# A change to a kernel

A Trainium2 kernel in raw Bass. Each change is traced through the code before it is run; then its result is given, and at the end why.

## The inputs

From the reference program:

~~~python
kernel_name = 'mk_recurrent_d1_jaxref_r8_9545c3'
~~~

The reference program's inputs, by name, type and shape:

~~~text
L0_attn_qkv: float32 [2, 1024, 256]
L0_attn_in_proj: float32 [768, 256]
L0_attn_in_proj_bias: float32 [768]
L0_attn_out_w: float32 [256, 256]
L0_attn_out_b: float32 [256]
L0_attn_alibi_slopes: float32 [16]
L0_ffn_w_norm: float32 [256]
L0_ffn_w_router: float32 [256, 32]
L0_ffn_w_gate: float32 [32, 256, 176]
L0_ffn_w_up: float32 [32, 256, 176]
L0_ffn_w_down: float32 [32, 176, 256]
L0_ffn_sw_gate: float32 [256, 704]
L0_ffn_sw_up: float32 [256, 704]
L0_ffn_sw_down: float32 [704, 256]
L0_ffn_w_shared_gate: float32 [256, 1]
~~~

## The kernel

This version passes the check below. Parts that the changes do not touch are left out, as marked.

~~~python
from contextlib import ExitStack
import concourse.bass as bass
from concourse import mybir
F32 = mybir.dt.float32
BF16 = mybir.dt.bfloat16
I32 = mybir.dt.int32
U32 = mybir.dt.uint32
ALU = mybir.AluOpType
ACT = mybir.ActivationFunctionType
AX_X = mybir.AxisListType.X
P = 128
B, S, D = 2, 1024, 256
T = B * S
NT = T // P
NQ = S // P
KC = D // P
H = 16
DH = D // H
E, TOPK, F, CAP = 32, 4, 176, 128
FE = F // 2
FS = 704
NF = -(-FS // P)
FSZ = [min(P, FS - P * c) for c in range(NF)]
# ... lines 24 to 30 stand in the diff
SPLIT_ROWS = 6 * DH
SHIFT = SPLIT_ROWS
ROWS = SHIFT + 3 + 12
# ... lines 34 to 40 stand in the diff
def step_tile(s):
    return NQ - 1 - s
# ... lines 43 to 46 left out
def build(nc, x, in_proj, in_b, out_w, out_b, slopes, w_norm, w_router, w_gate, w_up, w_down,
          sw_gate, sw_up, sw_down, w_sg, out):
    ctx = ExitStack()
    with ctx:
        def sb(name, shape, dt=F32):
            return ctx.enter_context(nc.sbuf_tensor(name, shape, dt))
        def sem(name):
            return ctx.enter_context(nc.semaphore(name))
# ... lines 55 to 57 left out
        moe_rows = dram("moe_rows", (T + CAP, D))
# ... lines 59 to 64 left out
        XN = sb("XN", [P, NT, D])
# ... lines 66 to 69 left out
        XFT = sb("XFT", [P, KC, T])
        SH = XNT[:, :, :].rearrange("p a (t d) -> p (a t) d", d=D)
        ATTS = stf.rearrange("p (b a s) -> p b a s", b=B, a=KC)
        VS = sb("VS", [P, UNITS, NQ * DH])
# ... lines 74 to 78 left out
        INW = pbf[:, 0:1536].rearrange("p (a d) -> p a d", a=6)
        OW = pbf[:, 2048:2560].rearrange("p (a d) -> p a d", a=2)
# ... lines 81 to 116 left out
        ET = sb("ET", [P, 2, BLK])
# ... lines 118 to 120 left out
        LG = sb("LG", [P, NT, E + 1])
        V8 = sb("V8", [P, NT, 8])
        I8 = sb("I8", [P, NT, 8], U32)
        LS0 = pbf[:, 7936:8448].rearrange("p (t e) -> p t e", e=E)
        LE = pbf[:, 8448:8960].rearrange("p (t e) -> p t e", e=E)
        W4 = sb("W4", [P, NT, TOPK])
        W4E = sb("W4E", [P, NT, TOPK])
# ... lines 128 to 134 stand in the diff
        MB = sb("MB", [P, NT, E], BF16)
        MC = sb("MC", [P, NT, E], BF16)
# ... lines 137 to 140 left out
        DI = sb("DI", [P, TOPK, NT], I32)
        RWS = sb("RWS", [P, NT, TOPK, 4], I32)
        TI = sb("TI", [P, E, 4], I32)
        TABS = sb("TABS", [P, E * 4], I32)
        TS = sb("TS", [P, KC, NT])
        XS = sb("XS", [P, KC, B, NQ])
        XS2 = sb("XS2", [P, KC, B, NQ])
# ... lines 148 to 154 stand in the diff
        VH = sb("VH", [P, 2, NQ, 2 * DH])
        OEV = sb("OEV", [P, SLOTS, 2, P])
# ... lines 157 to 163 stand in the diff
        ZROW = HS[0:H, 0:2, :].rearrange("p a n -> p (a n)").bitcast(BF16)
        XFB = sb("XFB", [P, KC, BLK])
        SGB = sb("SGB", [P, 2])
        PSB = ctx.enter_context(nc.psum_tensor("PSB", [P, 8, 512], F32))
        psf = PSB[:, :, :].rearrange("p a n -> p (a n)")
# ... lines 169 to 193 left out
        router_exp = sem("router_exp")
# ... lines 195 to 209 left out
        exp1_done = sem("exp1_done")
        p2_ready = sem("p2_ready")
        exp2_done = sem("exp2_done")
        clamp_done = sem("clamp_done")
        pv_done = sem("pv_done")
# ... lines 215 to 228 stand in the diff
        idx_ready = sem("idx_ready")
        xe_loaded = [sem(f"xe_loaded{r}") for r in range(2)]
        xet_ready = sem("xet_ready")
        ye_ready = sem("ye_ready")
        moe_added = sem("moe_added")
# ... lines 234 to 236 left out
        fin_z = sem("fin_z")
        fin_e = sem("fin_e")
# ... lines 239 to 250 left out
        def hold(eng, semaphore, count):
            eng.wait_ge(semaphore, count)
            eng.sem_inc(held, 1)
        def unit(it, k, per=1, add=0):
            return it * (SLOTS * per) + (per * k + add)
        def turn(it, k, n, per=1, add=0):
            return it * (SLOTS // n * per) + (per * (k // n) + add)
        def aux(it, k, a):
            n = 1 + AUX_TASKS * k + a
            return n % 2, it * (SLOTS * AUX_TASKS // 2) + n // 2
        def aux_index(task, last):
            return task - 1 if last and task > CA else task
        def silu_index(k, task):
            return 10 * (k // SLOTS) + 3 * (k % SLOTS) + (0 if k % SLOTS == 3 else {SA: 0, GU: 1, SB: 2}[task])
        def silu(it, k, task):
            return it * 10 + silu_index(k, task)
        def aux_done(it, k, task):
            if task == CB:
                return c_rows_ready, unit(it, k, 2, 2)
            if task == CA:
                return c_rows_ready, unit(it, k, 2, 3)
            if task == TR:
                return xet_ready, unit(it, k, 1, 1)
            if task == DN:
                return ye_ready, unit(it, k, 1, 1)
            if task != GU and k % SLOTS == 3:
                return shared_out, turn(it, k, SLOTS, 2, 1 if task == SA else 2)
# ... lines 278 to 288 stand in the diff
            x_t = x.rearrange("b (t p) d -> p (b t) d", p=P)
            for g in range(4):
                sp.dma_start(XN[:, 4 * g:4 * g + 4, :], x_t[:, 4 * g:4 * g + 4, :]).then_inc(x_loaded[g], 16)
# ... lines 292 to 294 left out
            sp.dma_start(RW[:, :, 0:E], w_router.rearrange("(a p) e -> p a e", p=P)).then_inc(rw_loaded, 16)
# ... lines 296 to 306 left out
            sp.dma_start(SWD[0:FSZ[-1], NF - 1, :], sw_down[P * (NF - 1):FS, :]).then_inc(sw_loaded, 16)
# ... lines 308 to 312 left out
            for b in range(B):
                qa = q_alibi[b * H:(b + 1) * H, 3:15].rearrange("h (p r) s -> h p r s", r=4)
                ka = k_alibi[b * H:(b + 1) * H, 3:15].rearrange("h (p r) s -> h p r s", r=4)
                for dst, r, src in ((qa, 0, None), (qa, 2, None), (ka, 1, None), (ka, 3, None),
# ... lines 317 to 319 left out
                    sp.dma_start(dst[:, :, r, :], source).then_inc(alibi_stored, 16)
# ... lines 321 to 325 left out
            sp.dma_start(moe_rows[0:T].rearrange("(t p) d -> p t d", p=P), XN[:, :, :]).then_inc(moe_started, 16)
            sp.dma_start(moe_rows[T:T + CAP], XN[:, 0, :]).then_inc(moe_started, 16)
# ... lines 328 to 342 left out
            def load_unit(u_head, u, slot):
                for dst, rows in ((QS, q_parts), (KS, k_parts)):
                    one = (rows[:, bass.ds(u_head, DH), :])
                    t = dst[slot]
                    if dst is QS:
                        plan = ((0, 0), (1, 1), (2, 2), (3, 0), (4, 1), (5, 0))
                    else:
                        plan = ((0, 0), (1, 0), (2, 0), (3, 1), (4, 1), (5, 2))
                    for r, part in plan:
                        sp.dma_start(t[r * DH:(r + 1) * DH, :], one[part]).then_inc(stack_loaded[slot], 16)
                sp.dma_start(QS[slot][SHIFT:ROWS, :], q_alibi[bass.ds(u, 1)].rearrange("a r s -> (a r) s"))\
                    .then_inc(stack_loaded[slot], 16)
                sp.dma_start(KS[slot][SHIFT:ROWS, :], k_alibi[bass.ds(u, 1)].rearrange("a r s -> (a r) s"))\
                    .then_inc(stack_loaded[slot], 16)
                sp.dma_start(WG[slot][:, :, :], w_gate[bass.ds(u, 1)].rearrange("o (a p) f -> p (o a) f", p=P))\
                    .then_inc(expert_loaded[slot], 16)
                sp.dma_start(WU[slot][:, :, :], w_up[bass.ds(u, 1)].rearrange("o (a p) f -> p (o a) f", p=P))\
# ... lines 360 to 374 stand in the diff
                hold(sp, o_evacuated, unit(it, k, 1, 1))
                rows = att_rows[bass.ds(unit(it, k, DH), DH), :].rearrange("d (t q) -> d t q", q=P)
                for c in range(4):
                    sp.dma_start(rows[:, c:NQ - c:NQ - 1 - 2 * c, :], OEV[32 * c:32 * c + DH, k % SLOTS, :, :])\
# ... lines 379 to 383 left out
            for r in range(SLOTS):
                sp.wait_ge(o_stored[r], 64 * (UNITS // SLOTS + 1))
            sp.dma_start(ATTS, att_rows.rearrange("(b a p) t -> p b a t", b=B, p=P)).then_inc(fin_loaded, 16)
            sp.wait_ge(pv_done, UNITS * NQ)
            sp.dma_start(X, x_t).then_inc(fin_loaded, 16)
            sp.wait_ge(moe_added, 16 * UNITS)
            sp.dma_start(XN[:, :, :], moe_rows[0:T].rearrange("(t p) d -> p t d", p=P)).then_inc(fin_loaded, 16)
# ... lines 391 to 396 left out
        def _(pe):
# ... lines 398 to 403 left out
            for m in range(4):
                o = begin(W0 + m)
                for a in range(2):
                    for c in range(KC):
                        src = INW[:, 2 * m + a, c * P:(c + 1) * P] if m < 3 else OW[:, a, c * P:(c + 1) * P]
# ... lines 409 to 475 left out
            def pass1(it, k, s, warm):
# ... lines 477 to 479 left out
                if s == 0:
                    pe.wait_ge(stack_loaded[slot], turn(it, k + 1, SLOTS, 14 * 16, 14 * 16))
                if warm:
                    if s == 0:
                        pe.wait_ge(exp1_done, unit(it, k, NQ, 7))
                    if s == 1:
                        pe.wait_ge(exp1_done, unit(it, k, NQ, 8))
                        pe.wait_ge(exp2_done, unit(it, k, NQ))
                if s >= 2:
                    pe.wait_ge(exp1_done, unit(it, k, NQ, NQ + {2: 1, 3: 2, 4: 3, 5: 3, 6: 5, 7: 4}[s]))
# ... lines 490 to 497 left out
            def pass2(it, k, s, last):
# ... lines 499 to 501 left out
                if s == 0:
                    pe.wait_ge(c_rows_ready, unit(it, k, 2, 1))
                if s == 4:
                    pe.wait_ge(c_rows_ready, unit(it, k, 2, 2))
                    if not last:
                        pe.wait_ge(exp1_done, unit(it, k, NQ, NQ + 4))
# ... lines 508 to 514 left out
                pe.matmul(psf[:, base:base + P], IDB[:, :], MK[:, :],
                          start=False, stop=True, skip_group_check=True).then_inc(p2_ready, 1)
            def values(it, k, s):
                j = step_tile(s)
                par = k % 2
# ... lines 520 to 536 left out
                ins.then_inc(pv_done, 1)
            def aux_begin(it, k, task, last=False):
                order = [t for t in range(AUX_TASKS) if not (last and t == CA)]
                a = order.index(task)
# ... lines 541 to 547 stand in the diff
                return PSB[:, AUX + b, :], aux_ready[b]
            def c_transpose(o, ready, half, parts_count):
                pe.wait_ge(c_parts_ready, parts_count)
                for i in range(4):
                    ins = pe.transpose(o[SHIFT:SHIFT + 3, i * P // 2:(i + 1) * P // 2].bitcast(BF16),
                                       C3[:, half, i, :], IDB[:, :])
                ins.then_inc(ready, 1)
            def expert_transpose(it, k, o, ready):
                pe.wait_ge(xe_loaded[k % 2], turn(it, k, 2, 16, 16))
                for c in range(KC):
                    ins = pe.transpose(o[:, c * P:(c + 1) * P], XE[:, k % 2, c * P:(c + 1) * P], IDF[:, :])
                ins.then_inc(ready, 1)
            def expert_up(it, k, o, ready):
                slot = k % SLOTS
                pe.wait_ge(expert_loaded[slot], turn(it, k, SLOTS, 48, 48))
                pe.wait_ge(xet_ready, unit(it, k, 1, 1))
# ... lines 564 to 570 left out
            def expert_down(it, k, o, ready):
                slot = k % SLOTS
                pe.wait_ge(silu_done, silu(it, k, GU) + 1)
# ... lines 574 to 576 left out
            def shared(it, k, o, ready, which):
                slot = k % SLOTS
                if slot < 3:
                    ch = 2 * slot + which
                    m = FSZ[ch]
                    if ch == 0:
                        pe.wait_ge(block_ready, turn(it, k, SLOTS, 2, 2))
                    for n, w in enumerate((SWG, SWU)):
                        for c in range(KC):
                            ins = pe.matmul(o[0:m, n * BLK:(n + 1) * BLK], w[:, c, ch * P:ch * P + m], XFB[:, c, :],
                                            start=(c == 0), stop=(c == KC - 1))
                else:
                    if which == 0:
                        pe.wait_ge(silu_done, silu(it, k, GU))
                    for ch in range(NF):
                        m = FSZ[ch]
                        ins = pe.matmul(o[:, 0:D], HS[0:m, ch, which * P:(which + 1) * P], SWD[0:m, ch, :],
                                        start=(ch == 0), stop=(ch == NF - 1))
                ins.then_inc(ready, 1)
# ... lines 596 to 599 left out
            def phase(it, k, first, last):
                for s in range(NQ):
                    if not last:
                        pass1(it, k, s, True)
                    pass2(it, k, s, last)
                    if s >= 2:
                        values(it, k, s - 2)
# ... lines 607 to 623 stand in the diff
            values(UNITS // SLOTS - 1, SLOTS - 1, 6)
            values(UNITS // SLOTS - 1, SLOTS - 1, 7)
            pe.wait_ge(fin_loaded, 48)
            pe.wait_ge(o_evacuated, UNITS)
            pe.wait_ge(exp2_done, UNITS * NQ)
# ... lines 629 to 637 left out
        def _(act):
# ... lines 639 to 641 left out
            def evacuate(n, dst, src):
                act.activation(dst, src, ACT.Copy).then_inc(pro_free[n % 8], 1)
# ... lines 644 to 651 left out
            for t in range(NT):
                act.wait_ge(xn_ready, t + 1)
                if t >= 2:
                    act.wait_ge(ss_ready, t - 1)
                act.activation(SQJ[:, t % 2, :], XN[:, t, :], ACT.Square, accum_out=SS[:, t:t + 1])\
# ... lines 657 to 663 stand in the diff
                    evacuate(n, dst[:, :, 2 * g * P:(2 * g + 2) * P].rearrange("p c (a m) -> p a c m", a=2),
                             task(n).rearrange("p (a c m) -> p a c m", a=2, c=KC))
            for g in range(2):
                n = R0 + g
                evacuate(n, LG[:, 8 * g:8 * g + 8, :],
                         task(n).rearrange("p (t e) -> p t e", e=64)[:, :, 0:E + 1])
            def qk(b):
                for j in range(8):
# ... lines 672 to 675 left out
                    act.activation(QV[i % 3], o, ACT.Identity, bias=BQS[:, m:m + 1],
                                   scale=SCALE if m < 2 else 1.0).then_inc(pro_free[n % 8], 1)
# ... lines 678 to 684 stand in the diff
            act.activation(UL[:, :, :].rearrange("p (b h) s -> p h b s", b=B),
                           o[:, 0:4 * H].rearrange("p (h b s) -> p h b s", h=H, b=B), ACT.Copy)\
                .then_inc(pro_free[U0 % 8], 1)
            def exp1(it, k, s):
                i, par = step_tile(s), (k + 1) % 2
# ... lines 690 to 692 left out
                act.activation(sc, sc, ACT.Exp, bias=NEGM[:, par, i:i + 1],
                               accum_out=LSUM[:, par, i:i + 1]).then_inc(exp1_done, 1)
            def exp2(it, k, s):
                base = P2_BANK[s] * 512
                if s == 0 and k >= 1:
                    act.wait_ge(pv_done, unit(it, k, NQ, 1 - NQ))
# ... lines 699 to 725 stand in the diff
                    act.wait_ge(block_ready, turn(it, k, SLOTS, 2, 2))
                    dst = SH[:, t, :] if isinstance(t, int) else SH[:, bass.ds(t, 1), :].rearrange("p o d -> p (o d)")
# ... lines 728 to 756 stand in the diff
                            act.wait_ge(ye_free, unit(it, k))
                        act.activation(YE[:, k % 2, :], o[:, 0:D], ACT.Copy,
                                       scale=IDX[:, k % SLOTS, 1:2].bitcast(F32)).then_inc(ye_ready, 1)
            phases(act, phase)
# ... lines 761 to 767 stand in the diff
            def root(stats, n):
                dve.wait_ge(sqrt_ready, n)
                link(dve.reciprocal(stats[:, 2, :], stats[:, 1, :]))
                link(dve.tensor_tensor(stats[:, 3, :], stats[:, 2, :], stats[:, 2, :], ALU.mult))
                link(dve.tensor_tensor(stats[:, 4, :], stats[:, 3, :], stats[:, 0, :], ALU.mult))
                link(dve.tensor_scalar(stats[:, 3, :], stats[:, 4, :], -0.5, 1.5, ALU.mult, ALU.add))
# ... lines 774 to 787 left out
            dve.tensor_scalar(NRM[:, 0, :], MV[:, :, 1], LN_EPS, None, ALU.add).then_inc(stat_ready, 1)
# ... lines 789 to 802 left out
            for t in range(NT):
                dve.tensor_scalar(XN[:, t, :], XN[:, t, :], MV[:, t, 0:1], NRM[:, 5, t:t + 1],
                                  ALU.subtract, ALU.mult).then_inc(xn_ready, 1)
# ... lines 806 to 809 left out
            dve.tensor_scalar(NR2[:, 0, :], SS[:, :], 1.0 / D, RMS_EPS, ALU.mult, ALU.add).then_inc(stat_ready, 1)
# ... lines 811 to 813 left out
            for t in range(NT):
                dve.scalar_tensor_tensor(out=XF[:, t, :], in0=XN[:, t, :], scalar=NR2[:, 5, t:t + 1],
                                         in1=WN[:, :], op0=ALU.mult, op1=ALU.mult).then_inc(xf_ready, 1)
            for n in (R0, R0 + 1):
                dve.wait_ge(pro_free[n % 8], n // 8 + 1)
            for t in range(NT):
                dve.max(V8[:, t, :], LG[:, t, 0:E]).then_inc(dve_self, 1)
                link.n += 1
            dve.wait_ge(dve_self, link.n)
# ... lines 823 to 829 stand in the diff
                    ins.then_inc(router_shifted, 1)
                else:
# ... lines 832 to 849 left out
            def qk_split(b):
                for j in range(8):
# ... lines 852 to 857 left out
                    link(dve.tensor_tensor(QV[r], QV[r], SPL[r][:, 0, :], ALU.subtract))
                    link(dve.tensor_copy(SPL[r][:, 1, :], QV[r]))
                    dve.tensor_tensor(SPL[r][:, 2, :], QV[r], SPL[r][:, 1, :], ALU.subtract).then_inc(split_ready, 1)
            dve.wait_ge(router_exp, 3)
            link(dve.tensor_reduce(ZS[:, :], LE[:, :, :], AX_X, ALU.add))
            link(dve.reciprocal(ZR[:, :], ZS[:, :]))
# ... lines 864 to 871 stand in the diff
                .then_inc(pro_free[POS0 % 8], 1)
            dve.wait_ge(pro_free[POS0 % 8], POS0 // 8 + 1)
            link(dve.tensor_reduce(PK[:, :, :], PROD, AX_X, ALU.add))
            link(dve.tensor_scalar(BAD[:, :, :], PK[:, :, :], float(CAP), float(CAP * E), ALU.is_ge, ALU.mult))
            link(dve.scalar_tensor_tensor(out=DST[:, :, :], in0=PK[:, :, :], scalar=float(E), in1=IDXF[:, :, :],
                                          op0=ALU.mult, op1=ALU.add))
# ... lines 878 to 887 left out
            dve.tensor_scalar(XS2[:, :, :, :], XS[:, :, :, :], FLOOR, None, ALU.mult).then_inc(tsum_ready, 1)
# ... lines 889 to 902 left out
            def row_max(it, k, s):
                i, par = step_tile(s), (k + 1) % 2
# ... lines 905 to 912 left out
            def c_rows(it, k, a, half, slot):
                b, before = aux(it, k, a)
                c0 = 512 if half == 0 else 0
# ... lines 916 to 946 stand in the diff
                    return
                ch = 2 * slot + (0 if task_ == SA else 1)
                if ch == 0 and k >= SLOTS:
                    b, before = aux(it, k - 1, SB)
                    dve.wait_ge(aux_ready[b], before + 1)
                silu_up(it, k, a, task_, HS[0:FSZ[ch], ch, :], FSZ[ch])
            def evacuate_heads(it, k):
                slot = k % SLOTS
                dve.wait_ge(pv_done, unit(it, k, NQ, NQ))
                dve.wait_ge(o_stored[slot], turn(it, k, SLOTS, 64, 64))
                u = unit(it, k)
                ul = UL[:, u, :] if isinstance(u, int) else UL[:, bass.ds(u, 1), :].rearrange("p o s -> p (o s)")
                dve.tensor_tensor(OEV[:, slot, :, :], PSB[:, O_BANK, 0:2 * P].rearrange("p (t q) -> p t q", q=P),
                                  ul.unsqueeze(2).broadcast_to([P, 2, P]), ALU.add).then_inc(o_evacuated, 1)
# ... lines 961 to 964 left out
            def phase(it, k, first, last):
                ix = lambda t: aux_index(t, last)
                for s in range(NQ):
                    if not last:
# ... lines 969 to 988 stand in the diff
                        if not first:
                            dve.wait_ge(aux_ready[b], before + 1)
                        silu_up(it, k, ix(GU), GU, HE[:, :, :].rearrange("p f c -> p (f c)"), FE)
                    if s == 7:
                        shared(it, k, ix(SB), SB)
            phases(dve, phase)
# ... lines 995 to 997 left out
            dve.wait_ge(ye_ready, UNITS)
            zf = XN[:, :, :].rearrange("p t d -> p (t d)")
            shf = SH.rearrange("p t d -> p (t d)")
            ef = XFT[:, :, :].rearrange("p c n -> p (c n)")
            vf = VS[:, :, :].rearrange("p u n -> p (u n)")
            xall = pbf[:, 0:T * D // P]
# ... lines 1004 to 1022 stand in the diff
        def _(pool):
# ... lines 1024 to 1052 left out
            pool.tensor_scalar(CNT[:, :, :], CNT[:, :, :], FLOOR, None, ALU.mult).then_inc(const_ready, 1)
            pool.memset(VH[:, :, :, :], 0.0).then_inc(const_ready, 1)
            link(pool.memset(TI[:, :, :], 0))
            pool.iota(TI[:, :, 2], [[0, E]], base=T, channel_multiplier=1).then_inc(table_tile, 1)
            link(pool.memset(RWS[:, :, :, 3], 0))
            pool.iota(RWS[:, :, :, 0], [[P, NT], [0, TOPK]], base=0, channel_multiplier=1).then_inc(token_ids, 1)
            pool.iota(RWS[:, :, :, 2], [[P, NT], [0, TOPK]], base=0, channel_multiplier=1).then_inc(token_ids, 1)
            pool.memset(RWS[:, :, :, 1], 0).then_inc(token_ids, 1)
# ... lines 1061 to 1083 stand in the diff
                for kk in range(TOPK):
                    pool.indirect_dma_start(
                        out=slot_table, out_offset=bass.IndirectOffsetOnAxis(ap=DI[:, kk, t:t + 1], axis=0),
                        in_=RWS[:, t, kk, :], in_offset=None, bounds_check=CAP * E - 1, oob_is_err=False)\
                        .then_inc(scattered, 16)
# ... lines 1089 to 1095 stand in the diff
            for n in range(V0, V0 + 8):
# ... lines 1097 to 1136 stand in the diff
def kernel(**inputs):
    import numpy as _np
# ... lines 1139 to 1151 left out
~~~

## The check

Each version is built for the chip and then run in the instruction-level simulator with its race detector on. The run must end, and the outputs must be finite and agree with the reference within bounds. A version can fail by a data race, a semaphore race, a deadlock, NaN or inf, wrong values, a read of memory that it has not written, or a refusal by the build. The simulator fills memory that was never written with NaN and refuses most reads of bytes that still belong to an earlier tile.

## Change 1, to the kernel above

~~~diff
--- before.py
+++ after.py
@@ -24,7 +24,8 @@
 SCALE = float(DH) ** -0.5
 FLOOR = 1e-10
 MASK = -1e30
-LEAST = -80.0
+LN_SLOPE = -0.6931471805599453 / (1 << 23)
+LN_BASE = 0.6931471805599453 * (127 - 0.0430)
 LN_EPS, RMS_EPS = 1e-5, 1e-6
 UNITS = B * H
 SLOTS = 4
@@ -34,7 +35,7 @@
 BLK = 256
 O_BANK, AUX = 5, 6
 PAD = 16
-CB, TR, SA, GU, CA, SB, DN = range(7)
+TR, CB, SA, GU, SB, CA, DN = range(7)
 AUX_TASKS = 7
 W0, XN0, XF0, R0, QK0, POS0, QK1, V0, U0 = 0, 4, 12, 20, 22, 30, 31, 39, 47
 PRO_TASKS = 48
@@ -128,7 +129,6 @@
         ZS = sb("ZS", [P, NT])
         ZR = sb("ZR", [P, NT])
         SGE = sb("SGE", [P, NT])
-        SG1 = sb("SG1", [P, NT])
         SG = sb("SG", [P, NT])
         IO32 = sb("IO32", [P, E])
         IDXF = sb("IDXF", [P, NT, TOPK])
@@ -148,7 +148,8 @@
         UL = sb("UL", [P, UNITS, 2])
         NEGM = sb("NEGM", [P, 2, NQ])
         LSUM = sb("LSUM", [P, 2, NQ])
-        LNL = sb("LNL", [P, 2, 4])
+        LNS = sb("LNS", [P, 2, 4])
+        LEX = sb("LEX", [P, 2, 4])
         CC = sb("CC", [P, 2, 4])
         CR = sb("CR", [P, 2, 2, 4])
         C3 = sb("C3", [P, 2, 4, 3], BF16)
@@ -157,7 +158,7 @@
         XE = sb("XE", [P, 2, D])
         XET = sb("XET", [P, KC, P])
         IDX = sb("IDX", [P, SLOTS, 4], I32)
-        RT = sb("RT", [P, 3, BLK])
+        RT = sb("RT", [P, BLK])
         HE = sb("HE", [FE, 2, CAP])
         HS = sb("HS", [P, NF, BLK])
         YE = sb("YE", [P, 2, D])
@@ -215,14 +216,14 @@
         v_ready = sem("v_ready")
         o_evacuated = sem("o_evacuated")
         o_stored = [sem(f"o_stored{r}") for r in range(SLOTS)]
-        ln_ready = sem("ln_ready")
+        seed_ready = sem("seed_ready")
+        seed_exp = sem("seed_exp")
         c_chain = sem("c_chain")
         c_parts_ready = sem("c_parts_ready")
         c_rows_ready = sem("c_rows_ready")
         aux_ready = [sem(f"aux_ready{b}") for b in range(2)]
         shared_out = sem("shared_out")
-        gate_ready = sem("gate_ready")
-        exp3_ready = sem("exp3_ready")
+        tanh_ready = sem("tanh_ready")
         silu_chain = sem("silu_chain")
         silu_done = sem("silu_done")
         block_ready = sem("block_ready")
@@ -278,11 +279,12 @@
             return silu_done, silu(it, k, task) + 1
         def phases(eng, phase):
             phase(0, 0, True, False)
+            phase(0, 1, False, False)
             with eng.Fori(0, UNITS // SLOTS - 1) as it:
-                for k in range(1, SLOTS + 1):
+                for k in range(2, SLOTS + 2):
                     phase(it, k, False, False)
-            for k in range(1, SLOTS):
-                phase(UNITS // SLOTS - 1, k, False, k == SLOTS - 1)
+            phase(UNITS // SLOTS - 1, 2, False, False)
+            phase(UNITS // SLOTS - 1, 3, False, True)
         block = ctx.enter_context(nc.Block())
         @block.sync
         def _(sp):
@@ -360,15 +362,15 @@
                     .then_inc(expert_loaded[slot], 16)
                 sp.dma_start(WD[slot][:, :, :], w_down[bass.ds(u, 1)].rearrange("o (a p) d -> p (o a) d", p=FE))\
                     .then_inc(expert_loaded[slot], 16)
-            for u in range(3):
+            for u in range(2):
                 load_unit(u * DH, u, u)
             def phase(it, k, first, last):
-                if first or not isinstance(it, int):
-                    if not first:
-                        hold(sp, p2_ready, unit(it, k, NQ))
-                        bank_, before = aux(it, k - 1, DN)
+                if k < 2 or not isinstance(it, int):
+                    if k >= 2:
+                        hold(sp, p2_ready, unit(it, k, NQ, -NQ))
+                        bank_, before = aux(it, k - 2, DN)
                         hold(sp, aux_ready[bank_], before + 1)
-                    load_unit(unit(it, k, DH, 3 * DH), unit(it, k, 1, 3), (k + 3) % SLOTS)
+                    load_unit(unit(it, k, DH, 2 * DH), unit(it, k, 1, 2), (k + 2) % SLOTS)
                 if not first:
                     store_heads(it, k - 1)
             def store_heads(it, k):
@@ -541,7 +543,7 @@
                 if a >= 2:
                     pe.wait_ge(*aux_done(it, k, order[a - 2]))
                 elif k >= 1:
-                    pe.wait_ge(*aux_done(it, k - 1, SB if a == 0 else DN))
+                    pe.wait_ge(*aux_done(it, k - 1, CA if a == 0 else DN))
                 elif a == 1:
                     pe.wait_ge(c_rows_ready, 1)
                 b, _ = aux(it, k, a)
@@ -607,17 +609,17 @@
                     elif not first:
                         values(it, k - 1, s + 6)
                     if s == 1:
+                        expert_transpose(it, k, *aux_begin(it, k, TR))
+                    if s == 2:
                         c_transpose(*aux_begin(it, k, CB), 1, unit(it, k, 2, 2))
-                    if s == 2:
-                        expert_transpose(it, k, *aux_begin(it, k, TR))
                     if s == 3:
                         shared(it, k, *aux_begin(it, k, SA), 0)
                     if s == 4:
                         expert_up(it, k, *aux_begin(it, k, GU))
-                    if s == 5 and not last:
+                    if s == 5:
+                        shared(it, k, *aux_begin(it, k, SB, last), 1)
+                    if s == 6 and not last:
                         c_transpose(*aux_begin(it, k, CA), 0, unit(it, k, 2, 3))
-                    if s == 6:
-                        shared(it, k, *aux_begin(it, k, SB, last), 1)
                     if s == 7:
                         expert_down(it, k, *aux_begin(it, k, DN, last))
             phases(pe, phase)
@@ -657,7 +659,7 @@
                     .then_inc(ss_ready, 1)
             act.wait_ge(stat_ready, 2)
             act.activation(NR2[:, 1, :], NR2[:, 0, :], ACT.Sqrt).then_inc(sqrt_ready, 1)
-            act.preload_act_table_set("natural_log_exp_and_others")
+            act.preload_act_table_set("exp_and_others")
             for base, dst in ((XN0, XNT), (XF0, XFT)):
                 for g in range(8):
                     n = base + g
@@ -678,7 +680,7 @@
             act.wait_ge(router_shifted, 1)
             act.activation(LE[:, :, :], LS0[:, :, :], ACT.Exp).then_inc(router_exp, 1)
             act.activation(W4E[:, :, :], W4[:, :, :], ACT.Exp).then_inc(router_exp, 1)
-            act.activation(SGE[:, :], SGE[:, :], ACT.Exp, scale=-1.0).then_inc(router_exp, 1)
+            act.activation(SGE[:, :], LG[:, :, E], ACT.Tanh, scale=0.5).then_inc(router_exp, 1)
             qk(0)
             qk(1)
             o = task(U0)
@@ -699,27 +701,26 @@
                 act.wait_ge(p2_ready, unit(it, k, NQ, s + 1))
                 act.activation(PB[:, k % 2, prob_offset(s):prob_offset(s) + (s + 1) * P],
                                psf[:, base:base + (s + 1) * P], ACT.Exp).then_inc(exp2_done, 1)
-            def ln_sum(it, k, half):
-                par = (k + 1) % 2
-                act.wait_ge(exp1_done, unit(it, k, NQ, NQ + 4 * half + 4))
-                if k >= 0:
-                    act.wait_ge(c_parts_ready, unit(it, k, 2, half + 1))
-                i0 = 4 - 4 * half
-                act.activation(LNL[:, half, :], LSUM[:, par, i0:i0 + 4], ACT.Ln).then_inc(ln_ready, 1)
+            def exp_seed(it, k, half):
+                n = unit(it, k, 2, half)
+                act.wait_ge(seed_ready, n + 1)
+                act.activation(LEX[:, half, :], LNS[:, half, :], ACT.Exp).then_inc(seed_exp, 1)
             def aux_task(it, k, a):
                 b, before = aux(it, k, a)
                 act.wait_ge(aux_ready[b], before + 1)
                 return PSB[:, AUX + b, :]
-            def exp3(it, k, a, task_, rows):
+            def tanh_gate(it, k, a, task_, rows):
                 z = silu_index(k, task_)
-                act.wait_ge(gate_ready, silu(it, k, task_) + 1)
-                act.activation(ET[0:rows, z % 2, :], ET[0:rows, z % 2, :], ACT.Exp, scale=-1.0)\
-                    .then_inc(exp3_ready, 1)
+                o = aux_task(it, k, a)
+                if z >= 2:
+                    act.wait_ge(silu_done, silu(it, k, task_) - 1)
+                act.activation(ET[0:rows, z % 2, :], o[0:rows, 0:BLK], ACT.Tanh, scale=0.5)\
+                    .then_inc(tanh_ready, 1)
             def shared(it, k, a, task_):
                 which = 0 if task_ == SA else 1
                 slot = k % SLOTS
                 if slot < 3:
-                    exp3(it, k, a, task_, FSZ[2 * slot + which])
+                    tanh_gate(it, k, a, task_, FSZ[2 * slot + which])
                 else:
                     o = aux_task(it, k, a)
                     t = turn(it, k, SLOTS, 2, which)
@@ -728,29 +729,29 @@
                     act.activation(dst, o[:, 0:D], ACT.Copy, scale=SGB[:, which:which + 1]).then_inc(shared_out, 1)
             for s in range(NQ):
                 exp1(0, -1, s)
-                if s == 3:
-                    ln_sum(0, -1, 0)
-            ln_sum(0, -1, 1)
+                if s == 5:
+                    exp_seed(0, 0, 0)
             def phase(it, k, first, last):
                 ix = lambda t: aux_index(t, last)
                 for s in range(NQ):
                     exp2(it, k, s)
                     if not last:
                         exp1(it, k, s)
-                    if s == 3:
-                        if not last:
-                            ln_sum(it, k, 0)
+                    if s == 0:
+                        exp_seed(it, k, 1)
+                    if s == 5 and not last:
+                        exp_seed(it, k + 1, 0)
+                    if s == 2:
                         o = aux_task(it, k, ix(TR))
                         act.activation(XET[:, :, :].rearrange("p c m -> p (c m)"), o[:, 0:D], ACT.Copy)\
                             .then_inc(xet_ready, 1)
                     if s == 4:
                         shared(it, k, ix(SA), SA)
                     if s == 5:
-                        exp3(it, k, ix(GU), GU, FE)
+                        tanh_gate(it, k, ix(GU), GU, FE)
+                    if s == 6:
+                        shared(it, k, ix(SB), SB)
                     if s == 7:
-                        shared(it, k, ix(SB), SB)
-                        if not last:
-                            ln_sum(it, k, 1)
                         o = aux_task(it, k, ix(DN))
                         act.wait_ge(idx_ready, unit(it, k, 1, 1))
                         if k >= 1:
@@ -761,7 +762,7 @@
             for g in range(NT // 2):
                 act.wait_ge(fin_z, g + 1)
                 e = XFT[:, :, :].rearrange("p c n -> p (c n)")[:, 512 * g:512 * (g + 1)]
-                act.activation(e, e, ACT.Exp, scale=-1.0).then_inc(fin_e, 1)
+                act.activation(e, XN[:, 2 * g:2 * g + 2, :].rearrange("p a d -> p (a d)"), ACT.Tanh, scale=0.5).then_inc(fin_e, 1)
         @block.vector
         def _(dve):
             link = Link(dve, dve_self)
@@ -823,7 +824,6 @@
             link(dve.tensor_tensor(LS0[:, :, :], LG[:, :, 0:E], V8[:, :, 0:1].broadcast_to([P, NT, E]), ALU.subtract))
             link(dve.tensor_tensor(W4[:, :, :], V8[:, :, 0:TOPK], V8[:, :, 0:1].broadcast_to([P, NT, TOPK]),
                                    ALU.subtract))
-            link(dve.tensor_scalar(SGE[:, :], LG[:, :, E], LEAST, None, ALU.max))
             for t in range(NT):
                 ins = dve.max_index(I8[:, t, :], V8[:, t, :], LG[:, t, 0:E])
                 if t == 0:
@@ -864,8 +864,7 @@
             dve.wait_ge(token_ids, 3)
             link(dve.tensor_tensor(RWS[:, :, :, 1].bitcast(F32), W4E[:, :, :],
                                    ZR[:, :].unsqueeze(2).broadcast_to([P, NT, TOPK]), ALU.mult))
-            link(dve.tensor_scalar(SG1[:, :], SGE[:, :], 1.0, None, ALU.add))
-            link(dve.reciprocal(SG[:, :], SG1[:, :]))
+            link(dve.tensor_scalar(SG[:, :], SGE[:, :], 0.5, 0.5, ALU.mult, ALU.add))
             pos = bank(POS0).rearrange("p (t e) -> p t e", e=E)
             dve.wait_ge(pro_ready[POS0 % 8], POS0 // 8 + 1)
             dve.tensor_tensor(PROD, OH, pos.unsqueeze(2).broadcast_to([P, NT, TOPK, E]), ALU.mult)\
@@ -916,31 +915,17 @@
                 dve.wait_ge(aux_ready[b], before + 1)
                 dve.tensor_copy(QS[slot][SHIFT:SHIFT + 3, c0:c0 + 512],
                                 PSB[SHIFT:SHIFT + 3, AUX + b, 0:256].bitcast(BF16)).then_inc(c_rows_ready, 1)
-            def gate(it, k, a, task_, rows):
-                b, before = aux(it, k, a)
-                z, n = silu_index(k, task_), silu(it, k, task_)
-                dve.wait_ge(aux_ready[b], before + 1)
-                if z >= 2:
-                    dve.wait_ge(silu_done, silu(it, k, task_) - 1)
-                dve.tensor_scalar(ET[0:rows, z % 2, :], PSB[0:rows, AUX + b, 0:BLK], LEAST, None, ALU.max)\
-                    .then_inc(gate_ready, 1)
             def silu_up(it, k, a, task_, dst, rows):
                 b, _ = aux(it, k, a)
                 z = silu_index(k, task_)
                 n = silu(it, k, task_)
                 psum = PSB[0:rows, AUX + b, :]
-                dve.wait_ge(exp3_ready, n + 1)
-                dve.tensor_scalar(RT[0:rows, 0, :], ET[0:rows, z % 2, :], 1.0, None, ALU.add).then_inc(silu_chain, 1)
-                dve.wait_ge(silu_chain, n * 3 + 1)
-                dve.reciprocal(RT[0:rows, 1, :], RT[0:rows, 0, :]).then_inc(silu_chain, 1)
-                dve.wait_ge(silu_chain, n * 3 + 2)
-                dve.tensor_tensor(RT[0:rows, 2, :], psum[:, 0:BLK], RT[0:rows, 1, :], ALU.mult)\
-                    .then_inc(silu_chain, 1)
-                dve.wait_ge(silu_chain, n * 3 + 3)
-                dve.tensor_tensor(dst, psum[:, BLK:2 * BLK], RT[0:rows, 2, :], ALU.mult).then_inc(silu_done, 1)
-            def shared_gate(it, k, a, task_):
-                if k % SLOTS < 3:
-                    gate(it, k, a, task_, FSZ[2 * (k % SLOTS) + (0 if task_ == SA else 1)])
+                dve.wait_ge(tanh_ready, n + 1)
+                dve.scalar_tensor_tensor(out=RT[0:rows, :], in0=ET[0:rows, z % 2, :], scalar=1.0,
+                                         in1=psum[:, 0:BLK], op0=ALU.add, op1=ALU.mult).then_inc(silu_chain, 1)
+                dve.wait_ge(silu_chain, n + 1)
+                dve.scalar_tensor_tensor(out=dst, in0=RT[0:rows, :], scalar=0.5, in1=psum[:, BLK:2 * BLK],
+                                         op0=ALU.mult, op1=ALU.mult).then_inc(silu_done, 1)
             def shared(it, k, a, task_):
                 slot = k % SLOTS
                 if slot == 3:
@@ -969,20 +954,15 @@
                         row_max(it, k, s)
                     if s == 2 and not first:
                         evacuate_heads(it, k - 1)
-                    if s == 2:
+                    if s == 3:
                         c_rows(it, k, ix(CB), 1, k % SLOTS)
-                    if s == 6 and not last:
+                    if s == 7 and not last:
                         c_rows(it, k, ix(CA), 0, (k + 1) % SLOTS)
-                    if s == 7:
-                        shared_gate(it, k, ix(SB), SB)
                     if s > 0:
                         clamp(it, k, s - 1)
                     elif not first:
                         clamp(it, k - 1, NQ - 1)
-                    if s == 4:
-                        shared_gate(it, k, ix(SA), SA)
                     if s == 5:
-                        gate(it, k, ix(GU), GU, FE)
                         shared(it, k, ix(SA), SA)
                     if s == 6:
                         b, before = aux(it, k - 1, DN)
@@ -1004,19 +984,18 @@
             fin = Link(dve, fin_chain)
             for g in range(NT // 2):
                 c = slice(512 * g, 512 * (g + 1))
-                fin(dve.tensor_tensor(zf[:, c], zf[:, c], shf[:, c], ALU.add))
-                dve.tensor_scalar(ef[:, c], zf[:, c], LEAST, None, ALU.max).then_inc(fin_z, 1)
+                dve.tensor_tensor(zf[:, c], zf[:, c], shf[:, c], ALU.add).then_inc(fin_z, 1)
             for g in range(NT // 2):
                 c = slice(512 * g, 512 * (g + 1))
                 dve.wait_ge(fin_e, g + 1)
                 dve.wait_ge(fin_mm, g + 1)
-                fin(dve.tensor_scalar(ef[:, c], ef[:, c], 1.0, None, ALU.add))
-                fin(dve.reciprocal(ef[:, c], ef[:, c]))
-                fin(dve.tensor_tensor(zf[:, c], zf[:, c], ef[:, c], ALU.mult))
+                fin(dve.scalar_tensor_tensor(out=zf[:, c], in0=ef[:, c], scalar=1.0, in1=zf[:, c],
+                                             op0=ALU.add, op1=ALU.mult))
                 fin(dve.tensor_tensor(vf[:, 0:512].rearrange("p (a d) -> p a d", a=2),
                                       PSB[:, g, :].rearrange("p (a d) -> p a d", a=2),
                                       OB[:, :].unsqueeze(1).broadcast_to([P, 2, D]), ALU.add))
-                fin(dve.tensor_tensor(vf[:, 512:1024], vf[:, 0:512], zf[:, c], ALU.mult))
+                fin(dve.scalar_tensor_tensor(out=vf[:, 512:1024], in0=vf[:, 0:512], scalar=0.5, in1=zf[:, c],
+                                             op0=ALU.mult, op1=ALU.mult))
                 dve.tensor_tensor(xall[:, c], xall[:, c], vf[:, 512:1024], ALU.add).then_inc(fin_out, 1)
                 dve.wait_ge(fin_out, g + 1)
         @block.gpsimd
@@ -1061,23 +1040,37 @@
             def chain(it, k, half):
                 par, i0 = k % 2, 4 - 4 * half
                 n = unit(it, k, 2, half)
-                pool.wait_ge(ln_ready, n + 1)
+                lsum, cc = LSUM[:, par, i0:i0 + 4], CC[:, half, :]
+                t, a = CR[:, half, 0, :], CR[:, half, 1, :]
+                hold(pool, exp1_done, unit(it, k, NQ, 4 * half + 4))
+                pool.tensor_scalar(LNS[:, half, :], lsum.bitcast(I32), LN_SLOPE, LN_BASE, ALU.mult, ALU.add)\
+                    .then_inc(seed_ready, 1)
+                hold(pool, seed_ready, n + 1)
                 if not (isinstance(it, int) and unit(it, k) == 0):
-                    pool.wait_ge(c_rows_ready, n - 1)
-                pool.tensor_tensor(CC[:, half, :], NEGM[:, par, i0:i0 + 4], LNL[:, half, :], ALU.subtract)\
-                    .then_inc(c_chain, 1)
-                hold(pool, c_chain, n * 5 + 1)
-                pool.tensor_copy(C3[:, half, :, 0], CC[:, half, :]).then_inc(c_chain, 1)
-                pool.wait_ge(c_chain, n * 5 + 2)
-                pool.tensor_tensor(CR[:, half, 0, :], CC[:, half, :], C3[:, half, :, 0], ALU.subtract)\
-                    .then_inc(c_chain, 1)
-                hold(pool, c_chain, n * 5 + 3)
-                pool.tensor_copy(C3[:, half, :, 1], CR[:, half, 0, :]).then_inc(c_chain, 1)
-                pool.wait_ge(c_chain, n * 5 + 4)
-                pool.tensor_tensor(CR[:, half, 1, :], CR[:, half, 0, :], C3[:, half, :, 1], ALU.subtract)\
-                    .then_inc(c_chain, 1)
-                hold(pool, c_chain, n * 5 + 5)
-                pool.tensor_copy(C3[:, half, :, 2], CR[:, half, 1, :]).then_inc(c_parts_ready, 1)
+                    hold(pool, c_rows_ready, n - 1)
+                pool.tensor_tensor(cc, NEGM[:, par, i0:i0 + 4], LNS[:, half, :], ALU.add).then_inc(c_chain, 1)
+                hold(pool, seed_exp, n + 1)
+                pool.tensor_tensor(t, lsum, LEX[:, half, :], ALU.mult).then_inc(c_chain, 1)
+                hold(pool, c_chain, n * 11 + 2)
+                pool.tensor_scalar(t, t, -1.0, None, ALU.add).then_inc(c_chain, 1)
+                hold(pool, c_chain, n * 11 + 3)
+                pool.tensor_scalar(a, t, -1 / 3, 0.5, ALU.mult, ALU.add).then_inc(c_chain, 1)
+                hold(pool, c_chain, n * 11 + 4)
+                pool.tensor_tensor(a, a, t, ALU.mult).then_inc(c_chain, 1)
+                hold(pool, c_chain, n * 11 + 5)
+                pool.tensor_scalar(a, a, -1.0, None, ALU.add).then_inc(c_chain, 1)
+                hold(pool, c_chain, n * 11 + 6)
+                pool.tensor_tensor(a, a, t, ALU.mult).then_inc(c_chain, 1)
+                hold(pool, c_chain, n * 11 + 7)
+                pool.tensor_tensor(cc, cc, a, ALU.add).then_inc(c_chain, 1)
+                hold(pool, c_chain, n * 11 + 8)
+                pool.tensor_copy(C3[:, half, :, 0], cc).then_inc(c_chain, 1)
+                hold(pool, c_chain, n * 11 + 9)
+                pool.tensor_tensor(t, cc, C3[:, half, :, 0], ALU.subtract).then_inc(c_chain, 1)
+                hold(pool, c_chain, n * 11 + 10)
+                pool.tensor_copy(C3[:, half, :, 1], t).then_inc(c_chain, 1)
+                hold(pool, c_chain, n * 11 + 11)
+                pool.tensor_tensor(C3[:, half, :, 2], t, C3[:, half, :, 1], ALU.subtract).then_inc(c_parts_ready, 1)
             pool.wait_ge(dest_ready, 1)
             pool.wait_ge(table_cleared, 16)
             for t in range(NT):
@@ -1089,7 +1082,6 @@
             pool.wait_ge(scattered, 16 * NT * TOPK)
             pool.dma_start(TABS[:, :], slot_table.rearrange("(c e) w -> c (e w)", e=E)).then_inc(table_loaded, 16)
             chain(0, 0, 0)
-            chain(0, 0, 1)
             pool.wait_ge(table_loaded, 16)
             pool.wait_ge(xf_stored, 16)
             pool.wait_ge(moe_started, 32)
@@ -1097,40 +1089,51 @@
                 pool.wait_ge(pro_free[n % 8], n // 8 + 1)
             def sbuf_cols(tile, start, n):
                 return tile[:, start:start + n] if isinstance(start, int) else tile[:, bass.ds(start, n)]
-            def phase(it, k, first, last):
+            def prepare(it, k):
                 slot, par = k % SLOTS, k % 2
-                if k >= 1:
-                    hold(pool, pv_done, unit(it, k, NQ, 1 - NQ))
+                if k >= 2:
+                    hold(pool, pv_done, unit(it, k, NQ, -NQ))
                 vflat = VS[:, :, :].rearrange("p u n -> p (u n)")
                 pool.tensor_copy(VH[:, par, :, 0:DH],
                                  sbuf_cols(vflat, unit(it, k, NQ * DH), NQ * DH)
                                  .rearrange("p (t d) -> p t d", d=DH)).then_inc(v_ready, 1)
                 pool.tensor_copy(IDX[:, slot, :], sbuf_cols(TABS, unit(it, k, 4), 4)).then_inc(idx_ready, 1)
                 hold(pool, idx_ready, unit(it, k, 1, 1))
-                if k >= 1:
-                    hold(pool, xet_ready, unit(it, k))
+                if k >= 2:
+                    hold(pool, xet_ready, unit(it, k, 1, -1))
                 pool.indirect_dma_start(
                     out=XE[:, par, :], out_offset=None, in_=xf_rows,
                     in_offset=bass.IndirectOffsetOnAxis(ap=IDX[:, slot, 0:1].bitcast(U32), axis=0),
                     bounds_check=T - 1, oob_is_err=False).then_inc(xe_loaded[par], 16)
-                if slot == 0:
-                    if k >= SLOTS:
-                        hold(pool, *aux_done(it, k - 1, SB))
-                    c0 = turn(it, k, SLOTS, BLK)
-                    src = XFT[:, :, c0:c0 + BLK] if isinstance(c0, int) else XFT[:, :, bass.ds(c0, BLK)]
-                    pool.tensor_copy(XFB[:, :, :], src).then_inc(block_ready, 1)
-                    pool.tensor_copy(SGB[:, :], sbuf_cols(SG, turn(it, k, SLOTS, 2), 2)).then_inc(block_ready, 1)
-                if not last:
-                    chain(it, k + 1, 0)
-                    chain(it, k + 1, 1)
+            def copy_block(it, k):
+                if k >= SLOTS:
+                    hold(pool, *aux_done(it, k - 1, SB))
+                c0 = turn(it, k, SLOTS, BLK)
+                src = XFT[:, :, c0:c0 + BLK] if isinstance(c0, int) else XFT[:, :, bass.ds(c0, BLK)]
+                pool.tensor_copy(XFB[:, :, :], src).then_inc(block_ready, 1)
+                pool.tensor_copy(SGB[:, :], sbuf_cols(SG, turn(it, k, SLOTS, 2), 2)).then_inc(block_ready, 1)
+            def scatter(it, k):
+                slot, par = k % SLOTS, k % 2
                 hold(pool, ye_ready, unit(it, k, 1, 1))
-                hold(pool, moe_added, unit(it, k, 16))
+                if k >= 1:
+                    hold(pool, moe_added, unit(it, k, 16))
                 pool.sem_inc(ye_free, 1)
                 pool.indirect_dma_start(
                     out=moe_rows, out_offset=bass.IndirectOffsetOnAxis(ap=IDX[:, slot, 2:3].bitcast(U32), axis=0),
                     in_=YE[:, par, :], in_offset=None, bounds_check=T + CAP - 1, oob_is_err=True,
                     compute_op=ALU.add).then_inc(moe_added, 16)
+            prepare(0, 0)
+            def phase(it, k, first, last):
+                chain(it, k, 1)
+                if k % SLOTS == 0:
+                    copy_block(it, k)
+                if not first:
+                    scatter(it, k - 1)
+                if not last:
+                    prepare(it, k + 1)
+                    chain(it, k + 1, 0)
             phases(pool, phase)
+            scatter(UNITS // SLOTS - 1, SLOTS - 1)
 _INS = ['L0_attn_qkv', 'L0_attn_in_proj', 'L0_attn_in_proj_bias', 'L0_attn_out_w', 'L0_attn_out_b',
         'L0_attn_alibi_slopes', 'L0_ffn_w_norm', 'L0_ffn_w_router', 'L0_ffn_w_gate', 'L0_ffn_w_up',
         'L0_ffn_w_down', 'L0_ffn_sw_gate', 'L0_ffn_sw_up', 'L0_ffn_sw_down', 'L0_ffn_w_shared_gate']
~~~

### Trace

1. The diff by hunk:
- Constants: `LEAST` goes, `LN_SLOPE` and `LN_BASE` come. The aux order becomes TR, CB, SA, GU, SB, CA, DN.
- Buffers: `SG1` and `LNL` go, `LNS` and `LEX` come, and `RT` shrinks to one row.
- Semaphores: `seed_ready`, `seed_exp`, `tanh_ready` replace `ln_ready`, `gate_ready`, `exp3_ready`.
- `phases` peels two units. SP loads two units ahead instead of three.
- PE: bank-reuse waits and task steps follow the new order.
- ACT: set `exp_and_others`, `Tanh` for gates, `exp_seed` instead of `ln_sum`.
- DVE: two-op silu, and c_rows at s=3 and s=7. The final gate is rewritten.
- Pool: `chain` computes -ln(L) by a seed and a series. The phase splits into `prepare`, `copy_block`, `scatter`.

2. Unit coverage. `phase(0,0)`, `phase(0,1)`, then it=0..6 with k=2..5 gives units 2..29, then (7,2) and (7,3) give 30 and 31. For k=5, slot is 1 and `turn` uses k//4=1, which agrees with it+1, k=1. `silu_index` carries 10*(k//4). All 32 units occur once.

3. Aux banks. n=1+7k+a, and the bank repeats every two tasks. For a=0 the predecessor is a=5 of the unit before, now CA; for a=1 it is DN. `aux_done(it, k - 1, CA if a == 0 else DN)` matches. In the last unit the order is TR,CB,SA,GU,SB,DN: DN has index 5, and `aux_index` gives 6-1=5 while SB stays 4. For k=0, TR takes n=1, bank 7, which the prologue's U0 also used. PE at s=0 has waited `exp1_done` for 7, and ACT issues those after the U0 copy in a strict FIFO, so that bank is free.

4. c_rows counts. The initial CA gives 1, CB(k) gives 2k+2, CA(k) gives 2k+3. PE pass2 at s=0 wants 2k+1 and at s=4 wants 2k+2. DVE supplies CB at s=3, from a transpose PE issues at s=2. Both are met before PE needs them.

5. SP loads. Phase k>=2 writes slot (k+2)%4, last used by unit k-2. `hold(sp, p2_ready, unit(it, k, NQ, -NQ))` is 8(k-1), all pass2 of units 0..k-2. `aux(it, k - 2, DN)` covers the expert weights. Units 0,1 load up front, 2,3 in phases 0,1, 4..31 in the loop. Phase (7,2) has k>=2 and an int `it`, so it loads nothing.

6. Chain counters. Eleven increments on `c_chain` per chain: cc, t, t-1, a, a*t, a-1, a*t, cc+a, C3[0], t, C3[1]. The waits run n*11+2 to n*11+11, each equal to everything issued so far. The +2 wait also covers the first cc write. The LNS read of the same engine is covered by `hold(pool, seed_ready, n + 1)`.

7. Chain mathematics. LNS = ln2*(127-0.043) - ln2*I/2^23, about -ln L with error near 0.03. LEX=exp(LNS), t=L*LEX-1, so -ln L = LNS - ln(1+t). The code forms t*(-1+t*(0.5-t/3)), the series of -ln(1+t); the residue t^4/4 is about 2e-7. The ScalarE page of the Trainium skill puts exp off by up to 165 ULP, about 2e-5. The int32 operand is converted to fp32, which costs about 5e-6. cc = NEGM + LNS + a keeps the old meaning.

8. Does ACT overwrite `LSUM` before Pool reads it? Pool reads LSUM[k%2] in chain(k,half); ACT rewrites that parity in phase k+1. Before that, ACT waits `seed_ready` for chain(k+1,0) at s=5 of phase k. Pool issues that seed only after the holds of chain(k,1), whose lsum read is counted at +2. Closed. NEGM: DVE's c_rows CB of phase k follows PE's wait for c_parts 2k+2, so both chain reads are over before row_max of phase k+1.

9. LNS, LEX, CR, C3 reuse. Chain n writes LNS after `seed_exp` n-1 was held. LEX is written after `seed_ready` n+1, behind the c_chain holds of chain n-2. `hold(pool, c_rows_ready, n - 1)` ends the PE reads of C3 and implies the last Pool read of t: for chain(k,1) it is 2k, CB(k-1); for chain(k+1,0) it is 2k+1, CA(k-1).

10. Can it lock? ACT at s=0 waits chain(k,1), which needs exp1_done 8k+8, from phase k-1. ACT at s=5 waits chain(k+1,0). Before it Pool runs scatter(k-1) (ye_ready k, ACT phase k-1) and prepare(k+1) (pv_done 8k, PE s=1 of phase k; xet_ready k, phase k-1). The seed wants exp1_done 8k+12, ACT s=3. PE at s=6 waits c_parts 2k+3, reached after ACT s=5. ACT DN(k) wants ye_free k, given by scatter(k-1), before chain(k+1,0). No cycle appears. In the prologue, ACT s=5 waits Pool's table scatters, which rest on router results of earlier ACT work; chain(0,0,0) comes before the V waits. The placing of `dest_ready` before DVE's row_max is left out.

11. Single `RT`: does the first op of silu n+1 overwrite what the second op of silu n still reads? No direct DVE wait exists. For SA then GU: PE at s=5 takes SB's bank only after `silu_done` of SA, then issues pass1(6), on which row_max(6) depends before GU's silu. For GU then SB: PE's CA at s=6 waits GU, then pass1(7). For SB then the next SA: DN waits SB. Slot 3 has GU only, guarded by CA. The row_max wait lines are left out, but row_max consumes that pass1 output. The last unit has one silu.

12. ET. `act.wait_ge(silu_done, silu(...) - 1)` means silu n-2 finished, the former reader of ET[z%2]. ACT reads the aux bank before `tanh_ready`; DVE reads it after, so the two engines do not meet there. Each new DVE op has one PSUM input and starts at partition 0 throughout.

13. Pool buffers. prepare(k) overwrites VH[k%2] after pv_done 8(k-1), all of unit k-2. XE[k%2] waits xet_ready k-1. IDX slot k%4 was read by scatter(k-4), finished by the moe_added hold in scatter(k-3). YE[k%2] is free because ye_free k follows moe_added 16(k-1). XFB and SGB wait the slot-3 SB output, which follows SA. The final `scatter(7,3)` brings moe_added to 512.

14. Gates. SiLU: (tanh(x/2)+1)*x, then 0.5*up, which is right. SG = 0.5*tanh+0.5. ACT reads LG after `router_shifted`, which follows DVE's wait on both LG evacuations. The ScalarE page of the Trainium skill lists exp and tanh in `exp_and_others`. Finally (tanh+1)*z and 0.5*v give v*z*sigmoid(z). ACT writes XFT after fin_z and after block_ready, beyond Pool's last read; DVE rewrites zf after fin_e.

15. Weighing. No fault is found. The riskiest new access is the shared `RT`, closed by PE's aux_begin wait on silu_done ahead of the next pass1; next is Pool's later LSUM read, closed by the seed_ready wait. Residual doubt lies in left-out lines, such as any other use of `LEAST`, and in the prologue order. A pass is the forecast.

Verdict before the run: it passes the check (chance of passing: 80 in 100).

### Result

The version passed the check.

## Why change 1 passed

A near version failed with a data race:

~~~text
RaceCondition: Single-core race (core 0)
READ(moe_rows) without proper synchronization with prior op WRITE(moe_rows) that updates moe_added to 64, but this READ only waited on moe_added >= 48. Both are SDMA packets (numbered per (queue, engine) ring, over the whole run, in the order their producers registered them): prior is packet #73 on SWDGE queue 0 (qPoolDynamic) engine 7; current is packet #75 on SWDGE queue 0 (qPoolDynamic) engine 0: different SDMA engines of one queue, and nothing but a waited semaphore orders packets across engines. Remedy: wait the earlier DMA's semaphore before issuing the later one, or keep every packet of [cut]
[cut]
~~~

From that version to this one:

~~~diff
--- before.py
+++ after.py
@@ -280,9 +280,10 @@
         def phases(eng, phase):
             phase(0, 0, True, False)
+            phase(0, 1, False, False)
             with eng.Fori(0, UNITS // SLOTS - 1) as it:
-                for k in range(1, SLOTS + 1):
+                for k in range(2, SLOTS + 2):
                     phase(it, k, False, False)
-            for k in range(1, SLOTS):
-                phase(UNITS // SLOTS - 1, k, False, k == SLOTS - 1)
+            phase(UNITS // SLOTS - 1, 2, False, False)
+            phase(UNITS // SLOTS - 1, 3, False, True)
         block = ctx.enter_context(nc.Block())
         @block.sync
@@ -362,13 +363,13 @@
                 sp.dma_start(WD[slot][:, :, :], w_down[bass.ds(u, 1)].rearrange("o (a p) d -> p (o a) d", p=FE))\
                     .then_inc(expert_loaded[slot], 16)
-            for u in range(3):
+            for u in range(2):
                 load_unit(u * DH, u, u)
             def phase(it, k, first, last):
-                if first or not isinstance(it, int):
-                    if not first:
-                        hold(sp, p2_ready, unit(it, k, NQ))
-                        bank_, before = aux(it, k - 1, DN)
+                if k < 2 or not isinstance(it, int):
+                    if k >= 2:
+                        hold(sp, p2_ready, unit(it, k, NQ, -NQ))
+                        bank_, before = aux(it, k - 2, DN)
                         hold(sp, aux_ready[bank_], before + 1)
-                    load_unit(unit(it, k, DH, 3 * DH), unit(it, k, 1, 3), (k + 3) % SLOTS)
+                    load_unit(unit(it, k, DH, 2 * DH), unit(it, k, 1, 2), (k + 2) % SLOTS)
                 if not first:
                     store_heads(it, k - 1)
~~~

The weak point is the accumulating scatter into `moe_rows`. `scatter` waits for the previous scatter only under `if k >= 1:`, and that `k` is the Python number inside the loop body, not the unit number.

The near version peeled one unit and ran `for k in range(1, SLOTS + 1)`. Its phase k=1 called `scatter(it, 0)`, so the hold was not emitted on any trip. The last wait before that was `scatter(0, 3)`'s, 16*3 = 48; unit 3's own scatter raises `moe_added` to 64. Unit 4 is `scatter(1, 0)` and skipped its wait for 64, which matches the printed 64 and 48.

This version adds `phase(0, 1, False, False)` and loops `for k in range(2, SLOTS + 2)`, so the looped calls have k = 1..4 and each emits `hold(pool, moe_added, unit(it, k, 16))`. The only call with k=0 is unit 0, which has no scatter before it. The tail calls use 1, 2 and 3.

The rule comes from the message and the Trainium skill's DMA page: wait the earlier DMA's semaphore before issuing the later one, for an accumulate reads its destination before it writes, so a write landing in between is lost. SP's load distance of two keeps the loads within 32 units under the new peeling.

On a chip. No chip run of this version is shown, and a pass in the simulator leaves that open.

The trace in hindsight. The forecast was right, but its reasons cover the deciding risk only in part. Step 2 counted the units correctly. Step 13 used "the moe_added hold in scatter(k-3)" without testing the guard `if k >= 1` against the loop's own k, and never examined the order of accesses to `moe_rows`.

Step 7 is false in "which costs about 5e-6": that rounding sits in the stored LNS, and `LEX` and t are formed from that same value, so the series removes it. Step 12 is false in "Each new DVE op has one PSUM input": the two silu ops do, while the SG op and the new final gate ops have none.

Steps 10 and 11 lean on left-out row_max lines. The pass settles the doubt on `LEAST`, and, for the simulator only, those on the prologue order and shared `RT`.

To carry over. When a helper is called with k-1 or k+1 inside a partly peeled loop, evaluate every Python guard on k for each call in the loop body, since a guard meant for the first unit can drop a wait on every trip.
